# A change to a kernel

A Trainium2 kernel in raw Bass. Each change is traced through the code before it is run; then its result is given, and at the end why.

## The inputs

The reference program's inputs, by name, type and shape:

~~~text
x: float32 [6250, 64]
src: int32 [200000]
dst: int32 [200000]
edge_attr_64: float32 [200000, 64]
L0_gnn_Wl1: float32 [64, 64]
L0_gnn_bl1: float32 [64]
L0_gnn_Wr1: float32 [64, 64]
L0_gnn_br1: float32 [64]
L0_gnn_We1: float32 [64, 64]
L0_gnn_att1: float32 [64]
L0_gnn_bo1: float32 [64]
L0_gnn_Wl2: float32 [64, 64]
L0_gnn_bl2: float32 [64]
L0_gnn_Wr2: float32 [64, 64]
L0_gnn_br2: float32 [64]
L0_gnn_We2: float32 [64, 64]
L0_gnn_att2: float32 [64]
L0_gnn_bo2: float32 [64]
L0_gnn_Wskip: float32 [64, 64]
L0_gnn_bskip: float32 [64]
L1_gnn_eps: float32 []
L1_gnn_W1: float32 [64, 64]
L1_gnn_b1: float32 [64]
L1_gnn_W2: float32 [64, 64]
L1_gnn_b2: float32 [64]
L1_gnn_gamma: float32 [64]
L1_gnn_beta: float32 [64]
L2_gnn_qk_w: float32 [64, 64]
L2_gnn_qk_b: float32 [64]
L2_gnn_v_w: float32 [64, 64]
L2_gnn_v_b: float32 [64]
L2_gnn_o_w: float32 [64, 64]
L2_gnn_o_b: float32 [64]
L2_gnn_ln_g: float32 [64]
L2_gnn_ln_b: float32 [64]
L3_gnn_W1: float32 [64, 128]
L3_gnn_b1: float32 [128]
L3_gnn_W2: float32 [128, 64]
L3_gnn_b2: float32 [64]
~~~

## The kernel

This version passes the check below. Parts that the changes do not touch are left out, as marked.

~~~python
import concourse.bass as bass
from concourse import mybir
from contextlib import ExitStack
import numpy as np
F32 = mybir.dt.float32
BF16 = mybir.dt.bfloat16
I32 = mybir.dt.int32
I16 = mybir.dt.int16
ALU = mybir.AluOpType
ACT = mybir.ActivationFunctionType
AX = mybir.AxisListType
P = 128
N = 6250
D = 64
E = 200000
NT = -(-N // P)
NP = NT * P
GE = 512
GC = GE // P
NG = -(-E // GE)
EP = NG * GE
NGC = -(-NG // P)
NGP = NGC * P
TG = 4
RING = 8
# ... lines 26 to 28 left out
HALF = P // 2
VCOLS = -(-(NG * NT + 2 * RING + DRAIN) // P)
VTAB = VCOLS * P
IDLE = HB - 1
NCH = EP // P
# ... lines 34 to 40 left out
NWC = -(-NW // P)
# ... lines 42 to 45 left out
FREE = 16
ROW = D
# ... lines 48 to 55 left out
    def sb(self, name, shape, dt=F32, ctx=None):
        return (ctx or self.ctx).enter_context(self.nc.sbuf_tensor(name, shape, dt))
    def ps(self, name, shape, dt=F32, ctx=None):
        return (ctx or self.ctx).enter_context(self.nc.psum_tensor(name, shape, dt))
    def sem(self, name):
        self.sems.append(self.held.enter_context(self.nc.semaphore(name)))
        return self.sems[-1]
# ... lines 63 to 68 left out
            def _(pool):
                for sem in k.sems:
                    pool.sem_clear(sem)
# ... lines 72 to 81 left out
        def _(dve):
            dve.memset(x_sb[:], 0.0).then_inc(s_z, 1)
            dve.memset(ones[:], 1.0)
        @block.sync
        def _(sp):
            sp.wait_ge(s_z, 1)
            sp.dma_start(x_sb[:, 0:full, :], x_d[0:full * P, :].rearrange("(t p) f -> p t f", p=P)).then_inc(s_x, 16)
            sp.dma_start(x_sb[0:N - full * P, full, :], x_d[full * P:N, :]).then_inc(s_x, 16)
            sp.wait_ge(s_x, 32)
# ... lines 91 to 140 left out
        def _(act):
            act.wait_ge(s_var, 1)
            act.activation(sd[:, 0:NT], var[:, 0:NT], ACT.Sqrt).then_inc(s_sd, 1)
def tile_groups():
    return [(a, min(a + TG, NT)) for a in range(0, NT, TG)]
@phase
def linear(nc, k, tag, h, w_d, width, out, ident):
    s_w, s_one = k.sem(tag + "_w"), k.sem(tag + "_one")
    s_turned, s_ht, s_made, s_out = (k.sem(tag + x) for x in ("_turned", "_ht", "_made", "_out"))
    groups = tile_groups()
    last = len(groups) - 1
    with ExitStack() as own:
        w_sb = k.sb(tag + "_w_sb", [D + 1, width], F32, own)
        ht = k.sb(tag + "_ht_sb", [D + 1, 2, TG * P], F32, own)
        turned = [k.ps(f"{tag}_tp{j}", [P, TG * P], F32, own) for j in range(2)]
        made = [k.ps(f"{tag}_mp{j}", [P, TG, P], F32, own) for j in range(2)]
        block = own.enter_context(nc.Block())
        @block.sync
        def _(sp):
            sp.dma_start(w_sb[:], w_d).then_inc(s_w, 16)
        @block.tensor
        def _(pe):
            def turn(g):
                a, z = groups[g]
                if g >= 2:
                    pe.wait_ge(s_ht, g - 1)
                for t in range(a, z):
                    op = pe.transpose(turned[g % 2][0:D, (t - a) * P:(t - a + 1) * P], h[:, t, :], ident[:])
                op.then_inc(s_turned, 1)
            def apply(g):
                a, z = groups[g]
                pe.wait_ge(s_ht, g + 1)
                if g >= 2:
                    pe.wait_ge(s_out, g - 1)
                for t in range(a, z):
                    op = pe.matmul(made[g % 2][:, t - a, 0:width], ht[:, g % 2, (t - a) * P:(t - a + 1) * P], w_sb[:],
                                   start=True, stop=True)
                op.then_inc(s_made, 1)
# ... lines 179 to 186 left out
        def _(act):
            for g, (a, z) in enumerate(groups):
                act.wait_ge(s_turned, g + 1)
                if g >= 2:
                    act.wait_ge(s_made, g - 1)
                n = (z - a) * P
                act.activation(ht[0:D, g % 2, 0:n], turned[g % 2][0:D, 0:n], ACT.Copy).then_inc(s_ht, 1)
        @block.vector
        def _(dve):
            dve.memset(ht[D:D + 1, :, :], 1.0).then_inc(s_one, 1)
            for g, (a, z) in enumerate(groups):
                dve.wait_ge(s_made, g + 1)
                dve.tensor_copy(out[:, a:z, 0:width], made[g % 2][:, 0:z - a, 0:width]).then_inc(s_out, 1)
# ... lines 200 to 202 left out
    s_code, s_tr, s_c, s_out, s_io = (k.sem("vl_" + x) for x in ("code", "turned", "codei", "stored", "iota"))
    full = NG // P
    with ExitStack() as own:
        sb = lambda n, s, d=F32: k.sb("vl_" + n, s, d, own)
# ... lines 207 to 211 left out
        whole = sb("whole", [P, 2, NGC])
# ... lines 213 to 229 left out
        block = own.enter_context(nc.Block())
# ... lines 231 to 251 left out
        def _(pool):
            pool.iota(rank[:], [[P, VCOLS]], base=0, channel_multiplier=1,
                      allow_small_or_imprecise_dtypes=True).then_inc(s_io, 1)
# ... lines 255 to 331 left out
        def _(pe):
            pe.wait_ge(s_code, 1)
            pe.transpose(tp[:, 0, :], grp[:, 0:P], ident[:])
            pe.transpose(tp[0:VCOLS - P, 1, :], grp[:, P:VCOLS], ident[:]).then_inc(s_tr, 1)
def split3(dve, src, parts, rest):
    dve.tensor_copy(parts(0), src)
    dve.drain()
    dve.tensor_tensor(rest, src, parts(0), ALU.subtract)
    dve.drain()
    dve.tensor_copy(parts(1), rest)
    dve.drain()
    dve.tensor_tensor(rest, rest, parts(1), ALU.subtract)
    dve.drain()
    dve.tensor_copy(parts(2), rest)
    dve.drain()
class Counting:
    def __init__(self, k, ctx):
        sb = lambda n, s, d=F32: k.sb("adj_" + n, s, d, ctx)
        self.low = sb("low", [P, NCH + SPARE])
# ... lines 351 to 357 left out
        self.tiles = sb("tiles", [P, 2, NT, WT, WD], BF16)
@phase
def adjacency_plan(nc, k, dstr_d, srcc_d, dstc_d, mm_d, wt_d, plan):
    s_in, s_mm, s_rt, s_bc, s_win, s_wt, s_tab = (k.sem("adj_" + x) for x in
                                                  ("in", "mm", "round", "bcast", "win", "wt", "tab"))
    s_cols, s_iota, s_set = k.sem("adj_cols"), k.sem("adj_iota"), k.sem("adj_set")
    BIG = 4096.0
    low, key, winbase, iota_lo, iota_key, wtab = (plan.low, plan.key, plan.winbase, plan.iota_lo, plan.iota_key,
                                                  plan.wtab)
    with ExitStack() as prep:
# ... lines 368 to 371 left out
        part = pb("part", [P, NCH], I32)
# ... lines 373 to 380 left out
        first = pb("first", [P, NWC])
        last = pb("last", [P, NWC])
        win_i = pb("win_i", [P, 2, NWC], I32)
        full = NCH // P
        block = prep.enter_context(nc.Block())
        @block.sync
        def _(sp):
            sp.wait_ge(s_set, 1)
            rows = dstr_d.rearrange("(c e) -> c e", e=P)
# ... lines 390 to 405 left out
        def _(pool):
            f = dict(allow_small_or_imprecise_dtypes=True)
            pool.iota(iota_lo[:], [[1, P]], base=0, channel_multiplier=0, **f)
            pool.iota(iota_key[:], [[1, WD * NT]], base=0, channel_multiplier=0, **f)
            pool.iota(up[:], [[1, NCH]], base=1, channel_multiplier=0, **f)
            pool.iota(wlo[:], [[WD * P, NWC]], base=0, channel_multiplier=WD, **f)
            pool.iota(winbase[:], [[WD * NT, NW]], base=0, channel_multiplier=0, **f)
            pool.drain().then_inc(s_iota, 1)
# ... lines 414 to 466 left out
def gat_tables(nc, k, tag, xlr, rows_d, xr_d):
    s_row, s_xr, s_out = k.sem(tag + "_rows"), k.sem(tag + "_xr"), k.sem(tag + "_rows_out")
    with ExitStack() as own:
        rows = k.sb(tag + "_rows_sb", [P, NT, ROW], F32, own)
# ... lines 471 to 473 left out
        block = own.enter_context(nc.Block())
        @block.vector
        def _(dve):
            dve.memset(none[:], 0.0)
            dve.tensor_copy(rows[:], xlr[:, :, 0:D])
            dve.drain().then_inc(s_row, 1)
            split3(dve, xlr[:, :, D:2 * D], lambda j: xr3[:, :, j, :], rest[:])
            dve.drain().then_inc(s_xr, 1)
        @block.sync
        def _(sp):
            sp.wait_ge(s_row, 1)
            sp.dma_start(rows_d.rearrange("(t p) f -> p t f", p=P), rows[:]).then_inc(s_out, 16)
            sp.dma_start(xr_d[HB:HB + 1, :, :].rearrange("b p f -> (b p) f"), none[:]).then_inc(s_out, 16)
            sp.wait_ge(s_xr, 1)
            for j in range(2):
                sp.dma_start(xr_d[0:HB, :, :].rearrange("(t b) p f -> b p t f", b=2)[j],
                             xr3[HALF * j:HALF * (j + 1), :, :, :].rearrange("p t q f -> p t (q f)")).then_inc(s_out, 16)
            sp.wait_ge(s_out, 64)
@phase
def gat_edges(nc, k, tag, ea_d, src_d, dst16_d, code_d, rows_d, xr_d, we_d, att_d, acc, top, ident,
# ... lines 494 to 502 left out
    s_hot = [k.sem(f"{tag}_hot_{x}") for x in ("first", "even", "odd")]
    s_used = [k.sem(f"{tag}_used_{x}") for x in ("first", "even", "odd")]
    s_window, s_empty, s_stored = (k.sem(f"{tag}_{x}") for x in ("window", "emptied", "stored"))
    w_first = second * (NW // 2)
    s_set, s_tab, s_w = k.sem(tag + "_set"), k.sem(tag + "_tab"), k.sem(tag + "_wts")
# ... lines 508 to 514 left out
    with ExitStack() as own:
        sb = lambda n, sh, d=F32: k.sb(f"{tag}_{n}", sh, d, own)
        codes = sb("codes", [1, VTAB + 2], I16)
        idx = sb("idx", [P, RING, GC], I32)
        rows = sb("rows", [P, RING, GC, D + 1])
# ... lines 520 to 536 left out
        sps = [k.ps(f"{tag}_sps{j}", [P, 512], F32, own) for j in range(2)]
# ... lines 538 to 540 left out
        block = own.enter_context(nc.Block())
        @block.sync
        def _(sp):
# ... lines 544 to 548 left out
            group = sp.alloc_register(tag + "_group")
            pair = sp.alloc_register(tag + "_sp_pair")
            half = [sp.alloc_register(f"{tag}_half{j}") for j in range(2)]
# ... lines 552 to 590 left out
        def _(dve):
# ... lines 592 to 620 left out
            pair = dve.alloc_register(tag + "_dve_pair")
# ... lines 622 to 632 left out
            def count_edges(step):
# ... lines 634 to 636 left out
                with dve.Fori(0, dve.snap(span[1], min_val=1, max_val=NCH // 2)):
                    turn = dve.snap(pair_turn, min_val=1, max_val=1 << 24)
# ... lines 639 to 643 left out
            def turn(i, woven):
                tiles = [dve.snap(r, min_val=0, max_val=IDLE) for r in carry]
                for u in range(TURN):
# ... lines 647 to 653 left out
                    node = iota_node[:, bass.ds(t, 1)]
# ... lines 655 to 669 left out
                    dve.tensor_copy(oldtop[:, o:o + 1], top[:, bass.ds(tm, 1)]).then_inc(s["olded"], 1)
                    a = acc[:, bass.ds(ta, 1), :].rearrange("p a f -> p (a f)")
                    dve.scalar_tensor_tensor(a, a, shrink[:, u % 4:u % 4 + 1],
                                             aps[:, 0:D + 1], ALU.mult, ALU.add).then_inc(s["acc"], 1)
# ... lines 674 to 691 left out
        def _(act):
            for n in ("fifth", "weight", "evac"):
                act.sem_inc(s[n], FREE)
            act.sem_inc(s_set, 1)
            act.wait_ge(s_set, 3)
            turns = act.value_load(turns_sb[0:1, 0:1], min_val=1, max_val=VTAB // RING)
            act.sem_inc(s_empty, 2)
            act.sem_inc(s_stored, 16)
            def visit(step, u):
                j = (u - 2) % 2
                act.wait_ge(s["top"], count("top", step, 2))
                act.wait_ge(s["turned"], count("turned", step, 4))
                act.activation(wts[:, j, :], masked[:, j, :], ACT.Exp, bias=newtop[:, j:j + 1], scale=-1.0)
                act.wait_ge(s["acc"], count("acc", step, 6))
                act.activation(shrink[:, (u - 2) % 4:(u - 2) % 4 + 1], oldtop[:, (u - 2) % 4:(u - 2) % 4 + 1], ACT.Exp,
                               bias=newtop[:, j:j + 1], scale=-1.0)
# ... lines 708 to 711 left out
                act.activation(relu[:, j, :], mps[j][:, 0:GE // 2], ACT.Copy, scale=0.2).then_inc(s["fifth"], 1)
                j = (u - 2) % 2
                act.wait_ge(s["turned"], count("turned", step, 2))
                act.wait_ge(s["sum"], count("sum", step, 4))
                act.activation(wtsT[:, j, :], tps[:], ACT.Copy).then_inc(s["evac"], 1)
            def empty(step, u, slot, part):
                act.wait_ge(s_window, step + 1)
                to = plan.tiles[:, bass.ds(slot, 1), :, part, :]
                act.activation(to.rearrange("p a h d -> p (a h) d"),
                               counts[u % 2][:, 0:WD * NT].rearrange("p (d h) -> p h d", h=NT), ACT.Copy).then_inc(s_empty, 1)
            def store(step, turn, to, what):
                act.wait_ge(s_empty, step + 3)
                act.wait_ge(s_stored, turn)
                act.dma_start(to, what).then_inc(s_stored, 16)
            half = NT // 2
# ... lines 727 to 737 left out
            with act.Fori(0, half) as i:
                slot = act.snap(i & 1, min_val=0, max_val=1)
# ... lines 740 to 751 left out
            act.wait_ge(s_stored, (half + 1) * 16 + 16)
        @block.tensor
        def _(pe):
            pe.wait_ge(s_w, 32)
            for n in ("message", "score", "turned", "sum"):
                pe.sem_inc(s[n], FREE)
            pe.sem_inc(s_set, 1)
            pe.wait_ge(s_set, 3)
            turns = pe.value_load(turns_sb[0:1, 0:1], min_val=1, max_val=VTAB // RING)
            for sem in s_used:
                pe.sem_inc(sem, 1)
# ... lines 763 to 765 left out
            def count_edges(step, bank):
# ... lines 767 to 773 left out
                with pe.Fori(0, pairs):
                    turn = pe.snap(pair_turn, min_val=1, max_val=1 << 24)
                    for b in range(2):
                        pe.wait_ge(s_hot[1 + b], turn)
# ... lines 778 to 780 left out
            def turn(i, woven):
                for u in range(RING):
# ... lines 783 to 793 left out
                    for c in (0, 2, 1, 3):
                        last = pe.matmul(mps[j][64 * (c // 2):64 * (c // 2) + 64, P * (c % 2):P * (c % 2) + P],
                                         rows[:, v, c, 0:D], ident[:], start=False, stop=(c % 2 == 1))
                    last.then_inc(s["message"], 1)
# ... lines 798 to 800 left out
                    for h in range(2):
                        last = pe.matmul(sps[j][:, h * (GE // 2):(h + 1) * (GE // 2)], att[:, h, :], relu[:, j, :],
                                         start=True, stop=True)
                    last.then_inc(s["score"], 1)
# ... lines 805 to 809 left out
                    for c in range(GC):
                        last = pe.transpose(tps[:, c * P:(c + 1) * P], wts[:, j, c * P:(c + 1) * P], ident[:])
                    last.then_inc(s["turned"], 1)
# ... lines 813 to 815 left out
                    for c in range(GC):
                        last = pe.matmul(aps[:, 0:D + 1], wtsT[:, j, c * P:(c + 1) * P], rows[:, v, c, 0:D + 1],
                                         start=(c == 0), stop=(c == GC - 1))
                    last.then_inc(s["sum"], 1)
# ... lines 820 to 824 left out
def gat_merge(nc, k, tag, acc, top):
    s_diff, s_exp = k.sem(tag + "_merge_diff"), k.sem(tag + "_merge_exp")
    with ExitStack() as own:
        odd = k.sb(tag + "_odd_top", [P, NT], F32, own)
# ... lines 829 to 832 left out
        scale = lambda p, j, a: fall[p, j, a:NT].unsqueeze(2).to_broadcast([p.stop - p.start, NT - a, D + 1])
        low, high, every = slice(0, HALF), slice(HALF, P), slice(0, P)
        block = own.enter_context(nc.Block())
        @block.vector
        def _(dve):
# ... lines 838 to 847 left out
            dve.wait_ge(s_exp, 1)
# ... lines 849 to 855 left out
        def _(act):
            act.wait_ge(s_diff, 1)
            act.activation(fall[:], fall[:], ACT.Exp).then_inc(s_exp, 1)
def gat_mean(nc, k, acc, out, bias_sb, st, add=None):
    with nc.Block() as block:
        @block.vector
        def _(dve):
            whole = acc[:].rearrange("p (t b) f -> p t b f", b=2)[:, :, 0, :]
            dve.tensor_scalar(st[:, 0, 0:NT], whole[:, :, D], 1e-16, None, ALU.add)
            dve.drain()
            dve.reciprocal(st[:, 1, 0:NT], st[:, 0, 0:NT])
            dve.drain()
            dve.tensor_tensor(out[:], whole[:, :, 0:D], per_node(st[:, 1, :]), ALU.mult)
            dve.drain()
            dve.tensor_tensor(out[:], out[:], bias_sb[:].unsqueeze(1).to_broadcast([P, NT, D]), ALU.add)
            if add is not None:
                dve.drain()
                dve.tensor_tensor(out[:], out[:], add[:], ALU.add)
@phase
def propagate(nc, k, tag, adj_d, src, parts, out, deg, scale=None):
    HOLD = 4
    s_in = [k.sem(f"{tag}_in{j}") for j in range(HOLD)]
    s_parts, s_mm, s_st, s_out = (k.sem(tag + x) for x in ("_parts", "_mm", "_staged", "_out"))
    W = 3 * D + 1
    LEFT = NT % HOLD
    with ExitStack() as own:
        adj = k.sb(tag + "_adj", [P, HOLD, NT * P], BF16, own)
# ... lines 883 to 886 left out
        block = own.enter_context(nc.Block())
        @block.sync
        def _(sp):
            def tile(t, b):
                sp.wait_ge(s_mm, t + 1)
                sp.dma_start(adj[:, b, :], adj_d[bass.ds(t, 1), :, :].rearrange("a p f -> (a p) f")).then_inc(s_in[b], 16)
            with sp.Fori(0, NT // HOLD) as i:
                for b in range(HOLD):
                    tile(i * HOLD + b, b)
            for b in range(LEFT):
                tile(NT - LEFT + b, b)
        @block.tensor
        def _(pe):
            pe.sem_inc(s_mm, HOLD)
            pe.wait_ge(s_parts, 1)
            def tile(t, turn, b):
                pe.wait_ge(s_st, t + 1)
                pe.wait_ge(s_in[b], turn * 16 + 16)
                pe.nop(nofuse=True)
                for hi in range(NT):
                    last = pe.matmul(banks[b % 2][:, 0:W], adj[:, b, hi * P:(hi + 1) * P], parts[:, hi, :],
                                     start=(hi == 0), stop=(hi == NT - 1))
                last.then_inc(s_mm, 1)
# ... lines 910 to 915 left out
        def _(act):
            act.sem_inc(s_st, 2)
            def tile(t, b):
                act.wait_ge(s_mm, t + (HOLD + 1))
                act.wait_ge(s_out, t + 1)
                act.activation(stage[:, b % 2, :], banks[b % 2][:, 0:W], ACT.Copy).then_inc(s_st, 1)
            with act.Fori(0, NT // HOLD) as i:
                for b in range(HOLD):
                    tile(i * HOLD + b, b)
            for b in range(LEFT):
                tile(NT - LEFT + b, b)
        @block.vector
        def _(dve):
# ... lines 929 to 933 left out
            dve.sem_inc(s_out, 2)
            dve.sem_inc(s_parts, 1)
# ... lines 936 to 950 left out
def mlp(nc, k, tag, h, wa_d, hid, wb_d, bias_row, out, ident):
    s_w, s_one, s_turned, s_ht, s_first, s_hidden, s_made, s_out = (k.sem(tag + x) for x in (
        "_w", "_one", "_turned", "_ht", "_first", "_hidden", "_made", "_out"))
    kb = hid + bias_row
    groups = tile_groups()
    last = len(groups) - 1
    with ExitStack() as own:
        wa = k.sb(tag + "_wa", [D + 1, hid], F32, own)
        wb = k.sb(tag + "_wb", [kb, D], F32, own)
        ht = k.sb(tag + "_ht_sb", [D + 1, 2, TG * P], F32, own)
        h2 = k.sb(tag + "_h2_sb", [kb, 2, TG * P], F32, own)
        turned = [k.ps(f"{tag}_tp{j}", [P, TG * P], F32, own) for j in range(2)]
        hidden = [k.ps(f"{tag}_hp{j}", [P, TG * P], F32, own) for j in range(2)]
        made = [k.ps(f"{tag}_mp{j}", [P, 512], F32, own) for j in range(2)]
        block = own.enter_context(nc.Block())
        @block.sync
        def _(sp):
            sp.dma_start(wa[:], wa_d).then_inc(s_w, 16)
            sp.dma_start(wb[:], wb_d).then_inc(s_w, 16)
        @block.tensor
        def _(pe):
            def turn(g):
                a, z = groups[g]
                if g >= 2:
                    pe.wait_ge(s_ht, g - 1)
                for t in range(a, z):
                    op = pe.transpose(turned[g % 2][0:D, (t - a) * P:(t - a + 1) * P], h[:, t, :], ident[:])
                op.then_inc(s_turned, 1)
            def first(g):
                a, z = groups[g]
                n = (z - a) * P
                pe.wait_ge(s_ht, g + 1)
                if g >= 2:
                    pe.wait_ge(s_hidden, g - 1)
                pe.matmul(hidden[g % 2][0:hid, 0:n], wa[:], ht[:, g % 2, 0:n], start=True, stop=True).then_inc(s_first, 1)
# ... lines 986 to 995 left out
            pe.wait_ge(s_w, 32)
            pe.wait_ge(s_one, 1)
# ... lines 998 to 1005 left out
        def _(act):
            for g, (a, z) in enumerate(groups):
                n = (z - a) * P
                act.wait_ge(s_first, g + 1)
                if g >= 2:
                    act.wait_ge(s_made, g - 1)
                act.activation(h2[0:hid, g % 2, 0:n], hidden[g % 2][0:hid, 0:n], ACT.Relu).then_inc(s_hidden, 1)
        @block.vector
        def _(dve):
# ... lines 1015 to 1017 left out
            dve.drain().then_inc(s_one, 1)
# ... lines 1019 to 1023 left out
            for g, (a, z) in enumerate(groups):
                n = (z - a) * P
                dve.wait_ge(s_turned, g + 1)
                if g >= 2:
                    dve.wait_ge(s_first, g - 1)
                dve.tensor_copy(ht[0:D, g % 2, 0:n], turned[g % 2][0:D, 0:n]).then_inc(s_ht, 1)
# ... lines 1030 to 1034 left out
def batch_norm(nc, k, z, h, x, ones, gb_d):
    s_g, s_sq, s_mm, s_var, s_sd, s_row, s_bp = (k.sem("bn_" + n) for n in
                                                 ("gb", "sq", "sums", "var", "sd", "row", "bcast"))
    lastp = N - (NT - 1) * P
    with ExitStack() as own:
        sb = lambda n, s: k.sb("bn_" + n, s, F32, own)
# ... lines 1041 to 1048 left out
        block = own.enter_context(nc.Block())
        wide = lambda v: v.unsqueeze(1).to_broadcast([P, NT, D])
        @block.sync
        def _(sp):
            sp.dma_start(gb[:], gb_d.rearrange("(o a) b -> o a b", o=1)).then_inc(s_g, 16)
        @block.vector
        def _(dve):
# ... lines 1056 to 1074 left out
            dve.tensor_scalar(st[:, 0, :], tot[0:1, 64:64 + D], 1.0 / N, EPS, ALU.mult, ALU.add).then_inc(s_var, 1)
# ... lines 1076 to 1079 left out
            dve.tensor_tensor(row[:, 0, :], st[:, 2, :], gb[:, 0, :], ALU.mult)
# ... lines 1081 to 1085 left out
            dve.tensor_tensor(z[:], z[:], wide(bc[:, 0, :]), ALU.mult)
            dve.drain()
            dve.tensor_tensor(z[:], z[:], wide(bc[:, 1, :]), ALU.add)
            dve.drain()
            dve.scalar_tensor_tensor(z[:], z[:], 0.0, h[:], ALU.max, ALU.add)
            dve.drain()
            dve.tensor_tensor(x[:], x[:], z[:], ALU.add)
        @block.tensor
        def _(pe):
            for j in range(2):
                pe.wait_ge(s_sq, j + 1)
                pe.matmul(tot[:, 64 * j:64 * j + D], ones[:], sums[:, j, :], start=True, stop=True).then_inc(s_mm, 1)
            pe.wait_ge(s_row, 1)
            pe.matmul(bp[:, 0:2 * D], ones[0:1, :], row[:].rearrange("o a f -> o (a f)"), start=True, stop=True).then_inc(s_bp, 1)
        @block.scalar
        def _(act):
# ... lines 1102 to 1108 stand in the diff
    PIECE = 7
    NPC = NT // PIECE
    SLOTS_IN = 4
    Q = 4
    quads = [(a, min(a + Q, NT)) for a in range(0, NT, Q)]
# ... lines 1114 to 1156 stand in the diff
        sums = k.sb("at_sums", [P, GT * P], F32, own)
        dens = k.sb("at_dens", [P, GT * P], F32, own)
        den = k.sb("at_den", [P, 2, GT], F32, own)
        sps = [k.ps(f"at_s{j}", [P, 512], F32, own) for j in range(4)]
        vps = k.ps("at_v", [P, 512], F32, own)
        dps = k.ps("at_d", [P, 512], F32, own)
        fps = k.ps("at_f", [P, 512], F32, own)
        block = own.enter_context(nc.Block())
        ex_slot = lambda c: c % 4 if c < END else 4
        wt_slot = lambda c: c % 8 if c < END else 8
# ... lines 1167 to 1172 stand in the diff
        def _(sp):
            def group(g, tiles):
                for p in range(NPC):
                    free = weights_of(g, p * PIECE - 22) if p >= 4 else weights_of(g, p * PIECE - 15 if p < 3 else -22)
                    sp.wait_ge(s_weight, free)
# ... lines 1178 to 1198 stand in the diff
                if j == 0:
                    pe.wait_ge(s_evac, g + 1)
# ... lines 1201 to 1207 stand in the diff
                    last = pe.matmul(dps[32 * h:32 * h + 32, 0:w], ones[:, 0:32], wt[:, wt_slot(c), 0:w],
                                     start=(c < 4), stop=(c + 4 >= NT))
                last.then_inc(s_quad, 1)
            def turn_back(g, tiles):
                pe.wait_ge(s_evac, g + 2)
                pe.wait_ge(s_out, g + 1)
                for a in range(tiles):
                    at = slice(a * P, a * P + P)
# ... lines 1216 to 1241 stand in the diff
                act.wait_ge(s_fold, g + 1)
# ... lines 1243 to 1256 stand in the diff
            group(GROUPS, LAST)
# ... lines 1258 to 1280 stand in the diff
                dve.drain()
                dve.reciprocal(den[:, 1, 0:tiles], den[:, 0, 0:tiles])
                dve.drain()
# ... lines 1284 to 1293 stand in the diff
            group(0, GT, True)
            with dve.Fori(1, GROUPS) as g:
                group(g, GT)
            group(GROUPS, LAST)
            finish(GROUPS, LAST)
def add_wide(nc, k, x, y, scale=None, shift=None, relu=False):
    with nc.Block() as block:
        @block.vector
        def _(dve):
            if scale is not None:
                dve.tensor_tensor(y[:], y[:], scale[:].unsqueeze(1).to_broadcast([P, NT, D]), ALU.mult)
                dve.drain()
                dve.tensor_tensor(y[:], y[:], shift[:].unsqueeze(1).to_broadcast([P, NT, D]), ALU.add)
                dve.drain()
            dve.tensor_tensor(x[:], x[:], y[:], ALU.add)
def gin_input(nc, k, z, h, eps_sb):
    with nc.Block() as block:
        @block.vector
        def _(dve):
            dve.tensor_scalar(eps_sb[:], eps_sb[:], 1.0, None, ALU.add)
            dve.drain()
            dve.scalar_tensor_tensor(z[:], h[:], eps_sb[:, 0:1], z[:], ALU.mult, ALU.add)
@phase
def degree_scale(nc, k, deg, dinv):
    s_d, s_r = k.sem("deg_plus"), k.sem("deg_root")
    with nc.Block() as block:
        @block.vector
        def _(dve):
            dve.tensor_scalar(deg[:, 0:NT], deg[:, 0:NT], 1.0, None, ALU.add).then_inc(s_d, 1)
            dve.wait_ge(s_r, 1)
            dve.reciprocal(dinv[:, 0:NT], dinv[:, 0:NT])
        @block.scalar
        def _(act):
            act.wait_ge(s_d, 1)
            act.activation(dinv[:, 0:NT], deg[:, 0:NT], ACT.Sqrt).then_inc(s_r, 1)
def gcn_output(nc, k, z, y, dinv, bias=None, x=None):
    with nc.Block() as block:
        @block.vector
        def _(dve):
            dve.tensor_tensor(z[:], z[:], y[:], ALU.add)
            dve.drain()
            dve.tensor_tensor(z[:], z[:], per_node(dinv), ALU.mult)
            if bias is not None:
                dve.drain()
                dve.tensor_tensor(z[:], z[:], bias[:].unsqueeze(1).to_broadcast([P, NT, D]), ALU.add)
                dve.drain()
                dve.tensor_tensor(x[:], x[:], z[:], ALU.add)
STAGE = "full"
def build(nc, ins, out_d, stage):
    ctx = ExitStack()
    with ctx:
        k = Kit(nc, ctx)
        dram = lambda n, s, d: nc.dram_tensor(n, s, d).ap()
# ... lines 1347 to 1353 left out
        adj_d = dram("adj_scr", (NT, P, NT * P), BF16)
        node = lambda n, c, w=D, d=F32: k.sb(n, [P, NT, w], d, c)
        x = node("x_sb", ctx)
        h = node("h_sb", ctx)
        ident = k.sb("ident", [P, P])
        ones = k.sb("ones", [P, P])
        identb = k.sb("identb", [P, P], BF16)
# ... lines 1361 to 1372 left out
        with ExitStack() as lay:
# ... lines 1374 to 1376 left out
            for n in (1, 2):
                tag = f"gat{n}"
                with ExitStack() as edges:
# ... lines 1380 to 1385 left out
                    gat_edges(nc, k, tag, ins["ea"], ins["src_g"], dst16_d.rearrange("(g e) -> g e", e=GE), code_d,
                              rows_d, xr_d, ins[f"we{n}"], ins[f"att{n}"], acc, top, ident, iota_node, turns, plan, adj_d, n - 1)
# ... lines 1388 to 1390 left out
                    else:
                        with ExitStack() as own:
                            skip = node("skip", own)
                            linear(nc, k, "skip", h, ins["wskip"], D, skip, ident)
# ... lines 1395 to 1399 left out
                else:
                    norm("in2", g, g, relu_in=True, add_to=x)
        if stage == "L0":
            return store_nodes(nc, k, x, out_d)
        norm("ln1", x, h, relu_out=True)
        z = node("z_sb", ctx)
        deg = k.sb("deg", [P, NT + 1])
        dinv = k.sb("dinv", [P, NT + 1])
        with ExitStack() as own:
            parts = node("gin_parts", own, 3 * D + 1, BF16)
            propagate(nc, k, "gin_sum", adj_d, h, parts, z, deg)
        gin_input(nc, k, z, h, eps_sb)
        mlp(nc, k, "gin_mlp", z, ins["gin_w1"], D, ins["gin_w2"], 1, z, ident)
        batch_norm(nc, k, z, h, x, ones, ins["gin_gb"])
        if stage == "L1":
# ... lines 1415 to 1425 stand in the diff
            return store_nodes(nc, k, x, out_d)
        norm("ln3", x, h, relu_out=True)
        degree_scale(nc, k, deg, dinv)
        parts = node("gcn_parts", ctx, 3 * D + 1, BF16)
        propagate(nc, k, "gcn1_sum", adj_d, h, parts, z, None, scale=dinv)
        gcn_output(nc, k, z, h, dinv)
        mlp(nc, k, "gcn_mlp", z, ins["gcn_w1"], P, ins["gcn_w2"], 0, h, ident)
        propagate(nc, k, "gcn2_sum", adj_d, h, parts, z, None, scale=dinv)
        gcn_output(nc, k, z, h, dinv, vec["gcn_b2"], x)
        store_nodes(nc, k, x, out_d)
def add_pair(nc, k, out, a, h):
    with nc.Block() as block:
        @block.vector
        def _(dve):
            dve.tensor_tensor(out[:], a[:, :, 0:D], h[:], ALU.add)
@phase
def load_vectors(nc, k, ins, vec, eps_sb):
    s = k.sem("vectors_in")
    with nc.Block() as block:
        @block.sync
        def _(sp):
            for n, v in vec.items():
                sp.dma_start(v[:], ins[n].to_broadcast([P, D])).then_inc(s, 16)
            sp.dma_start(eps_sb[:], ins["eps"].to_broadcast([P, 1])).then_inc(s, 16)
            sp.wait_ge(s, 16 * (len(vec) + 1))
@phase
def store_nodes(nc, k, x, out_d):
    s = k.sem("stored")
# ... lines 1454 to 1456 left out
        def _(sp):
            sp.dma_start(out_d[0:full * P, :].rearrange("(t p) f -> p t f", p=P), x[:, 0:full, :]).then_inc(s, 16)
            sp.dma_start(out_d[full * P:N, :], x[0:N - full * P, full, :]).then_inc(s, 16)
            sp.wait_ge(s, 32)
# ... lines 1461 to 1498 left out
def kernel(**inputs):
# ... lines 1500 to 1503 left out
    ins = {n: nc.dram_tensor(f"in_{n}", v.shape, mybir.dt.from_np(v.dtype), kind="ExternalInput").ap()
# ... lines 1505 to 1509 left out
~~~

## The check

Each version is built for the chip and then run in the instruction-level simulator with its race detector on. The run must end, and the outputs must be finite and agree with the reference within bounds. A version can fail by a data race, a semaphore race, a deadlock, NaN or inf, wrong values, a read of memory that it has not written, or a refusal by the build. The simulator fills memory that was never written with NaN and refuses most reads of bytes that still belong to an earlier tile. The race detector takes semaphore waits and drains, with what follows from them, as order. Queue order serves between TensorE's matmuls and transposes, except in the row-tile case below; on another engine it does not order a compute instruction's write after an earlier compute instruction's read, whatever the distance. It also counts as data races, when nothing orders them, two engines on one PSUM bank and 32-partition quadrant, reads included; two matmuls from different row tiles of one tiling mode into one bank and quadrant; and two Pool instructions in which different Q7 cores both read or both write the same 16 partitions, the cores being counted from each operand's start partition. A wait on an engine's compute instruction covers its earlier compute instructions. Most reads of SBUF or PSUM bytes last written under another tensor's name are refused, padding included.

## Change 1, to the kernel above

~~~diff
--- before.py
+++ after.py
@@ -1102,7 +1102,74 @@
             act.wait_ge(s_var, 1)
             act.activation(st[:, 1, :], st[:, 0, :], ACT.Sqrt).then_inc(s_sd, 1)
 @phase
-def attention(nc, k, adj_d, qkv, out, ident, identb, ones):
+def keys_and_values(nc, k, h, w_d, keys, values, ident):
+    s_w, s_one, s_turned, s_ht, s_keys, s_vals, s_kout, s_vout = (
+        k.sem("kv_" + x) for x in ("w", "one", "turned", "ht", "keys", "values", "keys_out", "values_out"))
+    groups = tile_groups()
+    last = len(groups) - 1
+    with ExitStack() as own:
+        wk = k.sb("kv_wk", [D + 1, 2, D], F32, own)
+        wv = k.sb("kv_wv", [D + 1, D], F32, own)
+        ht = k.sb("kv_ht", [D + 1, 2, TG * P], F32, own)
+        turned = [k.ps(f"kv_tp{j}", [P, TG * P], F32, own) for j in range(2)]
+        kp = [k.ps(f"kv_kp{j}", [P, TG * P], F32, own) for j in range(2)]
+        vp = [k.ps(f"kv_vp{j}", [P, 512], F32, own) for j in range(2)]
+        block = own.enter_context(nc.Block())
+        @block.sync
+        def _(sp):
+            for j in range(2):
+                sp.dma_start(wk[:, j, :], w_d[:, 0:D]).then_inc(s_w, 16)
+            sp.dma_start(wv[:], w_d[:, D:2 * D]).then_inc(s_w, 16)
+        @block.tensor
+        def _(pe):
+            def turn(g):
+                a, z = groups[g]
+                if g >= 2:
+                    pe.wait_ge(s_ht, g - 1)
+                for t in range(a, z):
+                    op = pe.transpose(turned[g % 2][0:D, (t - a) * P:(t - a + 1) * P], h[:, t, :], ident[:])
+                op.then_inc(s_turned, 1)
+            def apply(g):
+                a, z = groups[g]
+                n = (z - a) * P
+                pe.wait_ge(s_ht, g + 1)
+                if g >= 2:
+                    pe.wait_ge(s_kout, g - 1)
+                    pe.wait_ge(s_vout, g - 1)
+                    pe.nop(nofuse=True)
+                pe.matmul(kp[g % 2][:, 0:n], wk[:].rearrange("p a f -> p (a f)"), ht[:, g % 2, 0:n],
+                          start=True, stop=True).then_inc(s_keys, 1)
+                for t in range(a, z):
+                    op = pe.matmul(vp[g % 2][:, (t - a) * D:(t - a + 1) * D], ht[:, g % 2, (t - a) * P:(t - a + 1) * P],
+                                   wv[:], start=True, stop=True)
+                op.then_inc(s_vals, 1)
+            turn(0)
+            pe.wait_ge(s_w, 48)
+            pe.wait_ge(s_one, 1)
+            for g in range(1, last + 1):
+                turn(g)
+                apply(g - 1)
+            apply(last)
+        @block.scalar
+        def _(act):
+            for g, (a, z) in enumerate(groups):
+                act.wait_ge(s_turned, g + 1)
+                if g >= 2:
+                    act.wait_ge(s_vals, g - 1)
+                n = (z - a) * P
+                act.activation(ht[0:D, g % 2, 0:n], turned[g % 2][0:D, 0:n], ACT.Copy).then_inc(s_ht, 1)
+        @block.vector
+        def _(dve):
+            dve.memset(ht[D:D + 1, :, :], 1.0).then_inc(s_one, 1)
+            for g, (a, z) in enumerate(groups):
+                n = (z - a) * P
+                dve.wait_ge(s_keys, g + 1)
+                dve.tensor_copy(keys[:, a:z, :].rearrange("p t n -> p (t n)"), kp[g % 2][:, 0:n]).then_inc(s_kout, 1)
+                dve.wait_ge(s_vals, g + 1)
+                dve.tensor_copy(values[:, a:z, :].rearrange("p t f -> p (t f)"), vp[g % 2][:, 0:(z - a) * D]
+                                ).then_inc(s_vout, 1)
+@phase
+def attention(nc, k, adj_d, keys, values, out, ident, ones):
     GT = 4
     GROUPS = NT // GT
     LAST = NT - GROUPS * GT
@@ -1114,43 +1181,19 @@
     NQD = len(quads)
     END = NT - 1
     AHEAD = 64
+    PAIRS = NT // 2
     LOW, HIGH = float(np.exp(-5.0)), float(np.exp(5.0))
-    s_set, s_tr, s_copied = k.sem("at_set"), [k.sem(f"at_turned{j}") for j in range(2)], [k.sem(f"at_copied{j}") for j in range(2)]
+    s_set, s_ask = k.sem("at_set"), [k.sem(f"at_ask{j}") for j in range(2)]
     s_in = [k.sem(f"at_in{j}") for j in range(SLOTS_IN)]
+    s_low, s_late = k.sem("at_low"), k.sem("at_late")
     s_score, s_exp, s_clip, s_weight, s_quad, s_evac, s_fold, s_out = (
         k.sem("at_" + n) for n in ("score", "exp", "clipped", "weight", "quad", "evac", "folded", "out"))
     with ExitStack() as own:
-        sides = k.sb("at_sides", [P, NT, 5, P], BF16, own)
         fold = k.sb("at_fold", [P, D], F32, own)
         pick = k.sb("at_pick", [P, 1], F32, own)
-        with ExitStack() as prep:
-            split = k.sb("at_split", [P, NT, 3, D], BF16, prep)
-            turned = [k.ps(f"at_turned{j}", [P, 5, P], BF16, prep) for j in range(4)]
-            block = prep.enter_context(nc.Block())
-            @block.vector
-            def _(dve):
-                split3(dve, qkv[:, :, 0:D], lambda j: split[:, :, j, :], out[:])
-                dve.tensor_tensor(fold[:], ident[:, 0:D], ident[:, D:P], ALU.add)
-                dve.tensor_reduce(pick[:], ident[:].rearrange("p (a b) -> p a b", b=32)[:, :, 0], AX.X, ALU.add)
-                dve.drain().then_inc(s_set, 1)
-                for t in range(0, NT, 2):
-                    dve.wait_ge(s_tr[0], t // 2 + 1)
-                    dve.tensor_copy(sides[:, t, :, :], turned[t % 4][:]).then_inc(s_copied[0], 1)
-            @block.scalar
-            def _(act):
-                for t in range(1, NT, 2):
-                    act.wait_ge(s_tr[1], t // 2 + 1)
-                    act.activation(sides[:, t, :, :], turned[t % 4][:], ACT.Copy).then_inc(s_copied[1], 1)
-            @block.tensor
-            def _(pe):
-                pe.wait_ge(s_set, 1)
-                for t in range(NT):
-                    if t >= 4:
-                        pe.wait_ge(s_copied[t % 2], t // 2 - 1)
-                    for c, pair in enumerate(((0, 1), (2, 0), (0, 0), (1, 1), (0, 2))):
-                        for half, part in enumerate(pair):
-                            last = pe.transpose(turned[t % 4][half * D:half * D + D, c, :], split[:, t, part, :], identb[:])
-                    last.then_inc(s_tr[t % 2], 1)
+        five = k.sb("at_five", [P, 1], F32, own)
+        minus = k.sb("at_minus", [P, 1], F32, own)
+        ask = k.sb("at_ask", [P, 2, GT, P], F32, own)
         adj = k.sb("at_adj", [P, SLOTS_IN, GT, PIECE * P], BF16, own)
         ex = k.sb("at_ex", [P, 5, GT * P], F32, own)
         wt = k.sb("at_wt", [P, 9, GT * P], F32, own)
@@ -1167,6 +1210,10 @@
         folded = fps[:, 0:GT * (D + 1)].rearrange("p (a f) -> p a f", f=D + 1)
         def weights_of(g, c):
             return g * NT + (c + 1 + AHEAD)
+        def lows_of(g, c):
+            return g * PAIRS + (c // 2 + 1 + FREE)
+        def directs_of(g, c):
+            return g * (PAIRS + 1) + ((c + 1) // 2 if c != END else PAIRS + 1) + FREE
         def quads_of(g, j):
             return g * NQD + (j + 1 + FREE)
         @block.sync
@@ -1178,21 +1225,36 @@
                     sp.dma_start(adj[:, p % SLOTS_IN, 0:tiles, :],
                                  adj_d[bass.ds(g * GT, tiles), :, p * PIECE * P:(p + 1) * PIECE * P].rearrange("a p f -> p a f")
                                  ).then_inc(s_in[p % SLOTS_IN], 16)
-            with sp.Fori(0, GROUPS) as g:
-                group(g, GT)
+            def ask_next(g, slot):
+                sp.wait_ge(s_score, (g - 1) * NT)
+                sp.nop(nofuse=True)
+                sp.dma_start(ask[:, slot, :, :], keys[:, bass.ds(g * GT, GT), :]).then_inc(s_ask[slot], 16)
+            for slot in range(2):
+                sp.dma_start(ask[:, slot, :, :], keys[:, slot * GT:slot * GT + GT, :]).then_inc(s_ask[slot], 16)
+            group(0, GT)
+            with sp.Fori(0, GROUPS // 2 - 1) as i:
+                ask_next(i * 2 + 2, 0)
+                group(i * 2 + 1, GT)
+                ask_next(i * 2 + 3, 1)
+                group(i * 2 + 2, GT)
+            sp.wait_ge(s_score, (GROUPS - 1) * NT)
+            sp.dma_start(ask[:, 0, 0:LAST, :], keys[:, GROUPS * GT:NT, :]).then_inc(s_ask[0], 16)
+            group(GROUPS - 1, GT)
             group(GROUPS, LAST)
         @block.tensor
         def _(pe):
             pe.sem_inc(s_quad, FREE)
-            def scores(g, j, tiles):
+            pe.wait_ge(s_set, 1)
+            def scores(g, j, tiles, odd):
                 for c in range(*quads[j]):
-                    before = g * NT + (c - 3 if c >= 4 else c - 4 if c else 0)
-                    pe.wait_ge(s_exp, before + FREE)
-                    to = sps[c % 4][:, 0:tiles * P]
-                    ask = lambda part: sides[:, bass.ds(g * GT, tiles), 2 + part, :]
-                    pe.matmul(to, sides[:, c, 1, :], ask(2), start=True, stop=False)
-                    pe.matmul(to, sides[:, c, 0, :], ask(1), start=False, stop=False)
-                    pe.matmul(to, sides[:, c, 0, :], ask(0), start=False, stop=True).then_inc(s_score, 1)
+                    if c % 4 in (0, 2) and c:
+                        pe.wait_ge(s_low, lows_of(g, c - 4))
+                    else:
+                        pe.wait_ge(s_exp, directs_of(g, c - 4 if c >= 4 else c - 6 if c else -1))
+                    rows = slice(c % 2 * D, c % 2 * D + D)
+                    pe.matmul(sps[c % 4][:, 0:tiles * P], keys[rows, c, :],
+                              ask[rows, odd, 0:tiles, :].rearrange("p a n -> p (a n)"),
+                              start=True, stop=True).then_inc(s_score, 1)
             def total(g, j, tiles):
                 a, z = quads[j]
                 w = tiles * P
@@ -1201,7 +1263,7 @@
                 pe.wait_ge(s_weight, weights_of(g, z - 1))
                 for c in range(a, z):
                     h = c % 2
-                    pe.matmul(vps[h * D:h * D + D, 0:w], qkv[:, c, D:2 * D], wt[:, wt_slot(c), 0:w],
+                    pe.matmul(vps[h * D:h * D + D, 0:w], values[:, c, :], wt[:, wt_slot(c), 0:w],
                               start=(c < 2), stop=(c + 2 >= NT))
                 for c in range(a, z):
                     h = c % 4
@@ -1216,26 +1278,32 @@
                     pe.matmul(folded[:, a, 0:D], sums[:, at], fold[:], start=True, stop=True)
                     last = pe.matmul(folded[:, a, D:D + 1], dens[:, at], pick[:], start=True, stop=True)
                 last.then_inc(s_fold, 1)
-            def group(g, tiles, first=False):
+            def group(g, turn, tiles, odd, first=False):
+                pe.wait_ge(s_ask[odd], turn * 16 + 16)
+                pe.nop(nofuse=True)
                 for j in range(NQD):
-                    scores(g, j, tiles)
+                    scores(g, j, tiles, odd)
                     if j >= 2:
                         total(g, j - 2, tiles)
                     elif not first:
                         total(g - 1, NQD - 2 + j, GT)
                     if j == 3 and not first:
                         turn_back(g - 1, GT)
-            group(0, GT, True)
-            with pe.Fori(1, GROUPS) as g:
-                group(g, GT)
-            group(GROUPS, LAST)
+            group(0, 0, GT, 0, True)
+            with pe.Fori(0, GROUPS // 2 - 1) as i:
+                group(i * 2 + 1, i, GT, 1)
+                group(i * 2 + 2, i + 1, GT, 0)
+            group(GROUPS - 1, GROUPS // 2 - 1, GT, 1)
+            group(GROUPS, GROUPS // 2, LAST, 0)
             total(GROUPS, NQD - 2, LAST)
             total(GROUPS, NQD - 1, LAST)
             turn_back(GROUPS, LAST)
         @block.scalar
         def _(act):
             act.sem_inc(s_exp, FREE)
+            act.sem_inc(s_low, FREE)
             act.sem_inc(s_evac, 1)
+            act.wait_ge(s_set, 1)
             def evacuate(g, tiles):
                 w = tiles * P
                 act.wait_ge(s_quad, quads_of(g, NQD - 1))
@@ -1243,14 +1311,27 @@
                 act.nop(nofuse=True)
                 act.activation(sums[:, 0:w], vps[:, 0:w], ACT.Copy)
                 act.activation(dens[:, 0:w], dps[:, 0:w], ACT.Copy).then_inc(s_evac, 1)
+            def direct(g, c, w):
+                act.wait_ge(s_score, g * NT + (c + 1))
+                act.wait_ge(s_weight, weights_of(g, c - 4 if 4 <= c < END else c - 5 if c < 4 else -1))
+                act.activation(ex[:, ex_slot(c), 0:w], sps[c % 4][:, 0:w], ACT.Exp, scale=1.0 / 8.0).then_inc(s_exp, 1)
+            def low(g, c, w):
+                act.wait_ge(s_score, g * NT + (c + 1))
+                act.wait_ge(s_weight, weights_of(g, c - 4 if c >= 4 else c - 5))
+                act.activation(ex[:, ex_slot(c), 0:w], sps[c % 4][:, 0:w], ACT.Relu, bias=five[:], scale=1.0 / 8.0
+                               ).then_inc(s_low, 1)
+            def late(g, c, w):
+                act.wait_ge(s_low, lows_of(g, c))
+                act.activation(ex[:, ex_slot(c), 0:w], ex[:, ex_slot(c), 0:w], ACT.Exp, bias=minus[:]).then_inc(s_late, 1)
             def group(g, tiles, first=False):
-                for c in range(NT):
-                    w = tiles * P
-                    act.wait_ge(s_score, g * NT + (c + 1))
-                    act.wait_ge(s_weight, weights_of(g, c - 4 if 4 <= c < END else c - 5 if c < 4 else -1))
-                    act.activation(ex[:, ex_slot(c), 0:w], sps[c % 4][:, 0:w], ACT.Exp, scale=1.0 / 8.0).then_inc(s_exp, 1)
-                    if c == 7 and not first:
+                w = tiles * P
+                for c in range(0, END, 2):
+                    low(g, c, w)
+                    direct(g, c + 1, w)
+                    late(g, c, w)
+                    if c == 6 and not first:
                         evacuate(g - 1, GT)
+                direct(g, END, w)
             group(0, GT, True)
             with act.Fori(1, GROUPS) as g:
                 group(g, GT)
@@ -1258,23 +1339,34 @@
             evacuate(GROUPS, LAST)
         @block.vector
         def _(dve):
+            dve.tensor_tensor(fold[:], ident[:, 0:D], ident[:, D:P], ALU.add)
+            dve.tensor_reduce(pick[:], ident[:].rearrange("p (a b) -> p a b", b=32)[:, :, 0], AX.X, ALU.add)
+            dve.memset(five[:], 5.0)
+            dve.memset(minus[:], -5.0)
+            dve.drain().then_inc(s_set, 1)
             dve.sem_inc(s_weight, AHEAD)
             dve.sem_inc(s_out, 1)
             dve.sem_inc(s_fold, 1)
             def clip(g, c, w):
                 e = ex[:, ex_slot(c), 0:w]
-                dve.wait_ge(s_exp, g * NT + (c + 1 + FREE))
+                dve.wait_ge(s_exp, directs_of(g, c))
                 dve.tensor_scalar(e, e, HIGH, LOW, ALU.min, ALU.max).then_inc(s_clip, 1)
             def weigh(g, c, tiles):
                 p = c // PIECE
+                whole = c % 2 or c == END
+                view = lambda s: s.rearrange("p (a d) -> p a d", d=P)
+                w = view(wt[:, wt_slot(c), 0:tiles * P])
+                e = view(ex[:, ex_slot(c), 0:tiles * P])
+                a = adj[:, p % SLOTS_IN, 0:tiles, (c % PIECE) * P:(c % PIECE + 1) * P]
                 if c % PIECE == 0:
                     dve.wait_ge(s_in[p % SLOTS_IN], g * (16 if p == 3 else 32) + 16 * (1 + p // 4))
-                dve.wait_ge(s_clip, g * NT + (c + 1))
                 dve.wait_ge(s_quad, quads_of(g, c // Q - 2) if 8 <= c < END else quads_of(g, c // Q - 3) if c < 8 else quads_of(g, -1))
-                view = lambda s: s.rearrange("p (a d) -> p a d", d=P)
-                dve.tensor_tensor(view(wt[:, wt_slot(c), 0:tiles * P]), view(ex[:, ex_slot(c), 0:tiles * P]),
-                                  adj[:, p % SLOTS_IN, 0:tiles, (c % PIECE) * P:(c % PIECE + 1) * P], ALU.mult
-                                  ).then_inc(s_weight, 1)
+                if whole:
+                    dve.wait_ge(s_clip, g * (PAIRS + 1) + (c // 2 + 1))
+                    dve.tensor_tensor(w, e, a, ALU.mult).then_inc(s_weight, 1)
+                else:
+                    dve.wait_ge(s_late, g * PAIRS + (c // 2 + 1))
+                    dve.scalar_tensor_tensor(w, e, HIGH, a, ALU.min, ALU.mult).then_inc(s_weight, 1)
             def finish(g, tiles):
                 dve.wait_ge(s_fold, g + 2)
                 dve.tensor_scalar(den[:, 0, 0:tiles], folded[:, 0:tiles, D], 1e-30, None, ALU.max)
@@ -1284,10 +1376,12 @@
                 dve.tensor_tensor(out[:, bass.ds(g * GT, tiles), :], folded[:, 0:tiles, 0:D],
                                   den[:, 1, 0:tiles].unsqueeze(2).to_broadcast([P, tiles, D]), ALU.mult).then_inc(s_out, 1)
             def group(g, tiles, first=False):
-                clip(g, 0, tiles * P)
-                for c in range(1, NT):
-                    clip(g, c, tiles * P)
-                    weigh(g, c - 1, tiles)
+                for c in range(0, END, 2):
+                    clip(g, c + 1, tiles * P)
+                    weigh(g, c, tiles)
+                    if c == END - 2:
+                        clip(g, END, tiles * P)
+                    weigh(g, c + 1, tiles)
                     if c == 20 and not first:
                         finish(g - 1, GT)
                 weigh(g, END, tiles)
@@ -1415,11 +1509,12 @@
             return store_nodes(nc, k, x, out_d)
         norm("ln2", x, h, relu_out=True)
         with ExitStack() as own:
-            qkv = node("qkv", own, 2 * D)
-            linear(nc, k, "qkv_lin", h, ins["w_qkv"], 2 * D, qkv, ident)
-            attention(nc, k, adj_d, qkv, z, ident, identb, ones)
-            linear(nc, k, "o_lin", z, ins["w_o"], D, qkv, ident)
-            add_pair(nc, k, z, qkv, h)
+            keys = k.sb("keys", [P, NT, P], F32, own)
+            values = node("values", own)
+            keys_and_values(nc, k, h, ins["w_qkv"], keys, values, ident)
+            attention(nc, k, adj_d, keys, values, z, ident, ones)
+            linear(nc, k, "o_lin", z, ins["w_o"], D, values, ident)
+            add_pair(nc, k, z, values, h)
         norm("at_ln", z, z)
         add_wide(nc, k, x, z, vec["ln_g"], vec["ln_b"])
         if stage == "L2":
~~~

### Trace

1. The diff, hunk by hunk.
 - New phase `keys_and_values`: SBUF `wk`, `wv`, `ht`; PSUM `turned`, `kp`, `vp`, two each; eight semaphores; outputs `keys` [128,49,128] and `values` [128,49,64].
 - `attention` loses `sides`, `split`, four prep PSUM tensors and their block. It gains `ask`, `five`, `minus`, `s_ask`, `s_low`, `s_late`.
 - New count helpers `lows_of`, `directs_of`.
 - SP loads `ask` slots, with the loop unrolled by two.
 - PE scores use 64 rows of `keys` and `ask`; `total` reads `values`; the group loop is unrolled by two.
 - ACT splits tiles into `direct`, `low`, `late`.
 - DVE prepares the constants, clips only odd tiles and END, and clamps even tiles in the multiply.
 - `build` allocates `keys` and `values`, and `o_lin` writes `values`.

2. Constants: NT=49, GT=4, GROUPS=12, LAST=1, NQD=13, END=48, PAIRS=24, FREE=16.

3. `keys_and_values` operands. `wk` viewed as [65,128] against `ht` [65,n] gives `kp` [128,n] with n at most 512 fp32, one bank. `vp` takes four 64-column results. Each is a complete start/stop matmul, so clearing the bank's bits loses no partial sum. Six banks are in use. Both halves of `wk` and all of `wv` are loaded before `pe.wait_ge(s_w, 48)`, which needs all three DMAs in full. Row 64 of `ht` comes from the memset at partition 64, awaited through `s_one`.

4. Can an `ht`, `turned`, `kp` or `vp` slot be overwritten early? At g=2, `turn` waits `s_ht`≥1, the copy of group 0. ACT waits `s_vals`≥1, whose matmul follows the keys matmul of group 0, and the skill's TensorE page says matmuls complete in program order. `apply(2)` waits `s_kout`≥1 and `s_vout`≥1. At g=12 the values are 11, covering group 10. The last width is n=128 and the output slices are `[:,48:49,:]`. Nothing is left open, and all 49 tiles of both outputs get written.

5. `ask` slots. The first DMAs load groups 0 and 1. `ask_next(2,0)` waits `s_score`≥49, all of group 0. In trip i=4 it loads 10 and 11, waiting 441 and 490, so groups 8 and 9 are finished. The tail waits 11*49=539 before slot 0 takes group 12. PE waits 16 for groups 0 and 1, 32 for group 2, 96 for group 11 (six loads on `s_ask[1]`), and 112 for group 12 (seven loads on `s_ask[0]`). No two loads on one semaphore are in flight together, because each is behind scores that waited for the earlier full count.

6. Row tiles. `rows` is 0:64 for even c and 64:128 for odd c. Banks 0 and 2 receive only even c, including 48; banks 1 and 3 only odd c. Do two row tiles ever meet in one bank? At the group seam, 48 and then 0 both use bank 0 and rows 0:64. They never meet. `vps`, `dps` and `fps` get 128-row matmuls in other banks. The `s_score` increments alternate between row tiles; the skill's TensorE page gives matmul completion as in program order, so a count still names its matmul.

7. Bank reuse by PE.
 - c=0: `directs_of(g,-1)`=25g+16, so END of the previous group is read out of bank 0.
 - c=1: argument -5 gives 25g-2+16, hence 23 directs, through c=45, bank 1.
 - c=3: argument -3 gives 24 directs, through 47, bank 3.
 - c=2: `lows_of(g,-2)`=24g+16, through 46, bank 2.
 - c=4: low 0. c=5: direct 1. c=48: `lows_of(g,44)`=24g+23+16, low 44, bank 0.
 For g=0 the early values are at most 16, met by the seed. Every count names the right reader.

8. `ex` slots. Low 0 waits 49g-4+64, weights through 44 of the previous group, slot 0. Direct 1 reaches weight 45, low 2 weight 46, direct 3 weight 47. From c=4 each waits for c-4. END waits for the previous END in slot 4. `late` rereads ACT's own result after `s_low` reaches `lows_of(g,c)`, the increment of its `low`, so same-engine RAW and WAW are both held.

9. DVE counts. Clips run 1,3,...,47,END, 25 per group. `weigh(1)` waits 25g+1, `weigh(47)` 25g+24, END 25g+25. Even tiles wait `s_late` 24g+c/2+1: 1 for c=0, 24 for c=46. Weights are issued 0,1,...,47,48, so the `s_weight` formulas and adjacency slot frees still hold: p=4 waits for weight 6, the last user of slot 0. `wt` tiles 4 to 7 wait for previous quad 11 and tiles 0 to 3 for quad 10, matching slots modulo 8.

10. Does clipping END before `weigh(47)` close a cycle? Direct END needs score 48, which needs low 44, hence weight 40, hence quad 8, made at j=10. `weigh(44..47)` need quad 9, made at j=11 before the scores of j=12. Next, PE's j=0 total 11 needs weight 47, reachable since score 48 was issued before. There is no cycle.

11. Evacuation is after `late(6)`. It needs quad 12 of the previous group, issued at j=1 after scores 4 to 7. PE's `total(g,0)` at j=2 waits for evacuation, but ACT needs only scores 0 to 7 to reach it. PE's scores 8 to 11 need lows 4,6 and directs 5,7, all before the evacuation. `turn_back` at j=3 and `finish` after weight 21 follow, with weight 21 needing quad 3 made at j=5. Progress holds.

12. SP progress. `ask_next(2)` stands before adjacency group 1 and needs only group 0 scores, whose pieces are already issued. `ask_next(3)` follows pieces needing weights up to (1,20), whose scores PE supplies from slot 1. The last load precedes group 11 pieces and needs group 10 scores. This also moves.

13. Values. The removed code used `qkv[:,:,0:D]` for both sides, so `keys` against `ask` is the same product, from either duplicated half. exp(relu(s/8+5)-5) equals exp(max(s/8,-5)), and the `min` with HIGH finishes the clip. END and odd tiles keep both bounds. The DVE operation mixes fp32 and bf16 inputs, both SBUF from partition 0, and the engine computes in fp32.

14. First reads: `five`, `minus`, `fold`, `pick` are drained into `s_set`, which PE and ACT await. `values` is rewritten only in a later phase. SBUF shrinks by the 62720-byte `sides`, against 12544 net for `keys`/`values` plus 4096 for `ask`. Attention uses seven banks.

15. Forecast: the riskiest new access is the rewriting of an `ask` slot by DMA while two row tiles read it. `sp.wait_ge(s_score, (g - 1) * NT)` closes it, since the count needs all 49 scores of the earlier group. A pass is expected, with slight doubt over the row-tile increments.

Verdict before the run: it passes the check (chance of passing: 83 in 100).

### Result

The version passed the check. It also gave the right result on a Trainium2 chip.

## Why change 1 passed

A near version failed with a semaphore race:

~~~text
SemaphoreRace: PE (I-8828) waits for semaphore $120 at_ask >= 16, which can be met by SP (I-8690) (incremented it to 16) and also by SP (I-8691) (incremented it to 32): on hardware the wait may pass after either.
~~~

From that version to this one (the hunks that bear on the fault; one other is left out):

~~~diff
--- before.py
+++ after.py
@@ -1184,5 +1184,5 @@
     PAIRS = NT // 2
     LOW, HIGH = float(np.exp(-5.0)), float(np.exp(5.0))
-    s_set, s_ask = k.sem("at_set"), k.sem("at_ask")
+    s_set, s_ask = k.sem("at_set"), [k.sem(f"at_ask{j}") for j in range(2)]
     s_in = [k.sem(f"at_in{j}") for j in range(SLOTS_IN)]
     s_low, s_late = k.sem("at_low"), k.sem("at_late")
@@ -1226,16 +1226,18 @@
                                  adj_d[bass.ds(g * GT, tiles), :, p * PIECE * P:(p + 1) * PIECE * P].rearrange("a p f -> p a f")
                                  ).then_inc(s_in[p % SLOTS_IN], 16)
-            def ask_next(g, tiles):
-                sp.dma_start(ask[:, bass.ds(g & 1, 1), 0:tiles, :].rearrange("p o a n -> p (o a) n"),
-                             keys[:, bass.ds(g * GT, tiles), :]).then_inc(s_ask, 16)
-            sp.dma_start(ask[:, 0, :, :], keys[:, 0:GT, :]).then_inc(s_ask, 16)
-            sp.dma_start(ask[:, 1, :, :], keys[:, GT:2 * GT, :]).then_inc(s_ask, 16)
+            def ask_next(g, slot):
+                sp.wait_ge(s_score, (g - 1) * NT)
+                sp.nop(nofuse=True)
+                sp.dma_start(ask[:, slot, :, :], keys[:, bass.ds(g * GT, GT), :]).then_inc(s_ask[slot], 16)
+            for slot in range(2):
+                sp.dma_start(ask[:, slot, :, :], keys[:, slot * GT:slot * GT + GT, :]).then_inc(s_ask[slot], 16)
             group(0, GT)
-            with sp.Fori(1, GROUPS - 1) as g:
-                sp.wait_ge(s_score, g * NT)
-                ask_next(g + 1, GT)
-                group(g, GT)
+            with sp.Fori(0, GROUPS // 2 - 1) as i:
+                ask_next(i * 2 + 2, 0)
+                group(i * 2 + 1, GT)
+                ask_next(i * 2 + 3, 1)
+                group(i * 2 + 2, GT)
             sp.wait_ge(s_score, (GROUPS - 1) * NT)
-            sp.dma_start(ask[:, GROUPS % 2, 0:LAST, :], keys[:, GROUPS * GT:NT, :]).then_inc(s_ask, 16)
+            sp.dma_start(ask[:, 0, 0:LAST, :], keys[:, GROUPS * GT:NT, :]).then_inc(s_ask[0], 16)
             group(GROUPS - 1, GT)
             group(GROUPS, LAST)
@@ -1277,6 +1279,7 @@
                     last = pe.matmul(folded[:, a, D:D + 1], dens[:, at], pick[:], start=True, stop=True)
                 last.then_inc(s_fold, 1)
-            def group(g, tiles, odd, first=False):
-                pe.wait_ge(s_ask, g * 16 + 16)
+            def group(g, turn, tiles, odd, first=False):
+                pe.wait_ge(s_ask[odd], turn * 16 + 16)
+                pe.nop(nofuse=True)
                 for j in range(NQD):
                     scores(g, j, tiles, odd)
@@ -1287,10 +1290,10 @@
                     if j == 3 and not first:
                         turn_back(g - 1, GT)
-            group(0, GT, 0, True)
+            group(0, 0, GT, 0, True)
             with pe.Fori(0, GROUPS // 2 - 1) as i:
-                group(i * 2 + 1, GT, 1)
-                group(i * 2 + 2, GT, 0)
-            group(GROUPS - 1, GT, 1)
-            group(GROUPS, LAST, 0)
+                group(i * 2 + 1, i, GT, 1)
+                group(i * 2 + 2, i + 1, GT, 0)
+            group(GROUPS - 1, GROUPS // 2 - 1, GT, 1)
+            group(GROUPS, GROUPS // 2, LAST, 0)
             total(GROUPS, NQD - 2, LAST)
             total(GROUPS, NQD - 1, LAST)
~~~

The easiest place to break is the count that tells PE its `ask` slot has landed. SP issues the loads of slots 0 and 1 back to back. The near version let both raise one semaphore, through `.then_inc(s_ask, 16)`, and PE waited `pe.wait_ge(s_ask, g * 16 + 16)`. For group 0 that is 16. The message names this PE wait and two SP increments, to 16 and to 32, either of which can meet it.

The deciding rule comes from the message and from the DMA page of the Trainium skill: two DMAs in flight must not share a semaphore when a wait counts only the earlier one, because the parts of the later one can fill the count of the earlier one.

Here `s_ask` is a list, each load raises `s_ask[slot]`, and PE waits `pe.wait_ge(s_ask[odd], turn * 16 + 16)`. The first loads raise different semaphores. The next load into a slot stands behind `sp.wait_ge(s_score, (g - 1) * NT)`. For group 2 that is 49, reached only by scores issued after PE had seen the full 16 on `s_ask[0]`. The same wait protects the slot from being overwritten under its readers. The unroll by two lets each call name its slot's semaphore when the kernel is built, with a count per slot: 96 for group 11 after six loads, 112 for group 12 after seven.

The trace in hindsight. The forecast was right. Step 5 decided it: it gave each slot its own count, recounted here as 16, 16, 32, 96 and 112, and showed that no two loads on one semaphore overlap. The pass settles step 15's doubt about increments that alternate between row tiles, for the checker; the separate result from the Trainium2 chip agrees on the output. No step rested on a left-out line.

To carry over. When a change prefetches into two slots by DMA, check that two loads which can be in flight together raise different semaphores, unless every wait on a shared one counts both, and that each reload of a slot waits for work that itself waited for the slot's previous full count.
